# A change to a kernel

A Trainium2 kernel in raw Bass. Each change is traced through the code before it is run; then its result is given, and at the end why.

## The inputs

From the reference program:

~~~python
kernel_name = 'mk_adaln_attn_ffn_d1_seqx_r8_6647e6'
~~~

The reference program's inputs, by name, type and shape:

~~~text
x: float32 [4, 256, 128]
fside_Bx1x1024x16_0: float32 [4, 1, 128, 16]
cond_1024: float32 [4, 128]
L0_cond_W: float32 [128, 128]
L0_cond_fc_bias: float32 [128]
L0_attn_Wq: float32 [128, 1024]
L0_attn_Wkv: float32 [128, 2048]
L0_attn_Wo: float32 [1024, 128]
L0_attn_bo: float32 [128]
L0_attn_rel_emb: float32 [129, 64]
L0_cond2_W_z: float32 [128, 128]
L0_cond2_U_z: float32 [128, 128]
L0_cond2_C_z: float32 [128, 128]
L0_cond2_b_z: float32 [128]
L0_cond2_W_r: float32 [128, 128]
L0_cond2_U_r: float32 [128, 128]
L0_cond2_C_r: float32 [128, 128]
L0_cond2_b_r: float32 [128]
L0_cond2_W: float32 [128, 128]
L0_cond2_U: float32 [128, 128]
L0_cond2_C: float32 [128, 128]
L0_cond2_b: float32 [128]
L0_ffn_gate_w: float32 [8, 128]
L0_ffn_w_gate: float32 [8, 64, 128]
L0_ffn_w_up: float32 [8, 64, 128]
L0_ffn_w_down: float32 [8, 128, 64]
~~~

## The kernel

This version passes the check below. Parts that the changes do not touch are left out, as marked.

~~~python
from contextlib import ExitStack
import concourse.bass as bass
from concourse import mybir
F32 = mybir.dt.float32
F16 = mybir.dt.float16
BF16 = mybir.dt.bfloat16
U32 = mybir.dt.uint32
ALU = mybir.AluOpType
ACT = mybir.ActivationFunctionType
B, T, D = 4, 256, 128
RANK = 16
HEADS, DH = 16, 64
PAIRS = HEADS // 2
INNER = HEADS * DH
POS = 64
CH = 64
NCH = T // CH
GROUPS = NCH * B
RW = 2 * T
EB = 2 * POS + 4
FILL = (RW - EB) // 2
EW = T + CH - 1
SCALE = DH ** -0.5
EXPERTS, HID = 8, 64
LOWEST = 3.0e38
SPLIT = 4096.0
PERIOD = 16
BLOCK = PERIOD // 2
EARLY = 5
OVERLAP = GROUPS - EARLY
WIDE_BESIDE, WIDE = 54, 60
FILLER = 512
TOK = 128
TILES = B * T // TOK
TILE_STEPS = 14
TILE_MAIN = (4, 5, 6, 7, 8, 11, 12)
STEPS_TILE = TOK // B
def build(nc, x, side, cond, w_cond, fc_bias, wq, wkv, wo, bo, rel,
          w_z, u_z, c_z, b_z, w_r, u_r, c_r, b_r, w_c, u_c, c_c, b_c,
          gate_w, w_gate, w_up, w_down, out):
    with ExitStack() as ctx:
        def sb(name, shape, dt=F32):
            return ctx.enter_context(nc.sbuf_tensor(name, shape, dt))
        def sem(name):
            return ctx.enter_context(nc.semaphore(name))
        bank = [ctx.enter_context(nc.psum_tensor(f"bank{i}", [128, 512], F32)) for i in range(8)]
        skew = nc.dram_tensor("skew", (PAIRS, 128, EW), F32, kind="Internal").ap()
# ... lines 48 to 61 left out
        wu = sb("wu", [128, 3, D])
# ... lines 63 to 76 left out
        vbias = sb("vbias", [128, 3, B])
# ... lines 78 to 87 left out
        rsum = sb("rsum", [128, PAIRS])
        rinv = sb("rinv", [128, PAIRS])
        o_sb = sb("o_sb", [128, PAIRS, DH])
        oT = sb("oT", [128, PAIRS, CH])
        x1T = sb("x1T", [128, T, B])
        up32 = sb("up32", [128, D])
        parts = sb("parts", [128, 2, 3, D], BF16)
        uw = sb("uw", [128, 2, 2, 3, D], BF16)
        uc = sb("uc", [128, D])
        trz = sb("trz", [128, 2, 2, B])
        st = {n: sb(n, [128, 2, WIDE if dt == F16 or n == "q8" else B], dt) for n, dt in (
            ("hh", F32), ("d8", F32), ("q8", F32),
            ("b1", F16), ("b8", F32), ("b2", F16), ("z8", F32), ("g1", F16), ("g8", F32), ("g2", F16))}
        hist = x_nat[:, :, :].rearrange("p a d -> p (a d)").rearrange("p (t b) -> p t b", b=B)
        hs = sb("hs", [128, B, STEPS_TILE])
        xs = sb("xs", [128, B, STEPS_TILE])
        lg = sb("lg", [128, EXPERTS])
        top = sb("top", [128, 8])
        idx = sb("idx", [128, 8], U32)
# ... lines 107 to 110 left out
        zeros = sb("zeros", [128, 512], F16)
# ... lines 112 to 133 left out
        t_done, pt_ready, pv_done, o_ready = sem("t_done"), sem("pt_ready"), sem("pv_done"), sem("o_ready")
        rinv_ready = sem("rinv_ready")
        ot_done, oT_ready, wo_done, x1_ready = sem("ot_done"), sem("oT_ready"), sem("wo_done"), sem("x1_ready")
        u_self = sem("u_self")
        gru_init = sem("gru_init")
        bits_set, seed_ok = sem("bits_set"), sem("seed_ok")
        rz_pre, c_pre = sem("rz_pre"), sem("c_pre")
        trz_ok, hh_ok = sem("trz_ok"), sem("hh_ok")
        q8_ok = sem("q8_ok")
        b1_ok, b8_ok, b2_ok, z8_ok = sem("b1_ok"), sem("b8_ok"), sem("b2_ok"), sem("z8_ok")
        g1_ok, g8_ok, g2_ok, d8_ok = sem("g1_ok"), sem("g8_ok"), sem("g2_ok"), sem("d8_ok")
        hist_ok = sem("hist_ok")
        hs_ok, xs_ok, th_ok, rwt_ok, aT_ok = sem("hs_ok"), sem("xs_ok"), sem("th_ok"), sem("rwt_ok"), sem("aT_ok")
        lg_done, g_done, u_done, at_done, y_done = sem("lg_done"), sem("g_done"), sem("u_done"), sem("at_done"), sem("y_done")
        lg_ok, top_ok, idx_ok, idxf_ok, mask_ok = sem("lg_ok"), sem("top_ok"), sem("idx_ok"), sem("idxf_ok"), sem("mask_ok")
        gm_ok, sg_ok, um_ok, ah_ok, y_ok = sem("gm_ok"), sem("sg_ok"), sem("um_ok"), sem("ah_ok"), sem("y_ok")
        stored = sem("stored")
        block = ctx.enter_context(nc.Block())
        col = lambda v: v.rearrange("(p a) -> p a", a=1)
        def due(k, lag):
            for back in range(2):
                if (k + PERIOD * back - lag) % 2 == 0 and 0 <= k + PERIOD * back - lag < PERIOD:
                    return (k + PERIOD * back - lag) // 2, back
            return None
        def periods(engine, body):
            none = ((False, False), (False, False))
            body(0, ((True, True), (False, False)), (), False)
            with engine.Fori(1, OVERLAP - 1) as i:
                body(i, ((True, True), (True, True)), (), False)
            body(OVERLAP - 1, ((True, False), (True, True)), (), False)
            body(OVERLAP, ((False, False), (True, False)), (), False)
            body(OVERLAP + 1, none, ((0, 0), (1, 0)), False)
            with engine.Fori(OVERLAP + 2, T // PERIOD - 1) as i:
                body(i, none, ((1, 1), (0, 0), (1, 0)), False)
            body(T // PERIOD - 1, none, ((1, 1), (0, 0)), True)
        def tiles_at(i, k, tiles):
            for j, back in tiles:
                step = k + PERIOD * back - BLOCK * j
                if 0 <= step < TILE_STEPS:
                    yield 2 * (i - back - OVERLAP - 1) + j, step
        def e_bank(u, beside):
            return bank[3] if beside else bank[u % 2]
        def s_bank(u, beside):
            return bank[4] if beside else bank[2 + u % 2]
        def o_bank(u, beside):
            return bank[6 + u % 2] if beside else bank[4 + u % 2]
        def rz_cols(k, gate=0, n=2 * B):
            at = (k % BLOCK * 2 + gate) * B
            return bank[k // BLOCK][:, at:at + n]
        def c_cols(k, n=B):
            return bank[2][:, k * B:k * B + n]
        def kqv_bank(n):
            return bank[2 + n % KQV_BANKS]
        def kqv_out(item, src, copy):
            kind, a, s = item
            if kind == "k":
                return copy(kT[:, 2 * s:2 * s + 2, a, :], src[:, :].rearrange("p (b n) -> p b n", b=2))
            if kind == "q":
                return copy(qT[:, :, 2 * s:2 * s + 2, a, :], src[:, :].rearrange("p (b c n) -> p c b n", b=2, c=NCH))
            return copy(v_sb[:, a // 2, 4 * s:4 * s + 4, a % 2, :], src[:, :].rearrange("p (h d) -> p h d", h=4))
        @block.sync
        def _(sp):
            sp.dma_start(x_nat[:, :, :], x.rearrange("b (a p) d -> p (b a) d", p=128)).then_inc(ld["x"], 16)
            sp.dma_start(f_nat[:, :, :], side.rearrange("b a p r -> p (b a) r")).then_inc(ld["cond"], 16)
            for e in range(2):
                sp.dma_start(rel_nat[:, e, :], rel[0:128, :]).then_inc(ld["rel"], 16)
                sp.dma_start(rel_end[e * DH:(e + 1) * DH, 0:1], rel[2 * POS:2 * POS + 1, :].rearrange("a d -> d a")).then_inc(ld["rel"], 16)
                sp.dma_start(rel_end[e * DH:(e + 1) * DH, 1:2], rel[0:1, :].rearrange("a d -> d a")).then_inc(ld["rel"], 16)
            sp.dma_start(wo_sb[:, :, :], wo.rearrange("(u p) d -> p u d", p=128)).then_inc(ld["att"], 16)
            for k, vec in enumerate((bo, b_r, b_z, b_c)):
                sp.dma_start(cols[:, k + 1:k + 2], col(vec)).then_inc(ld["gru"], 16)
            sp.dma_start(gate_nat[:, :], gate_w).then_inc(ld["ffn"], 16)
            for j, w_ in enumerate((w_gate, w_up)):
                sp.dma_start(ffn_nat[:, j, :].rearrange("p (a d) -> p a d", a=4),
                              w_.rearrange("e n d -> (e n) d").rearrange("(a p) d -> p a d", p=128)).then_inc(ld["ffn"], 16)
            sp.dma_start(ffn_nat[:, 2, :].rearrange("p (e n) -> p e n", e=EXPERTS),
                          w_down.rearrange("e d n -> d e n")).then_inc(ld["ffn"], 16)
            for k, (w_, u_, c_) in enumerate(((w_r, u_r, c_r), (w_z, u_z, c_z), (w_c, u_c, c_c))):
                sp.dma_start(wc[:, k, :], c_).then_inc(ld["gru"], 16)
                sp.dma_start(wx[:, k, :], w_).then_inc(ld["gru"], 16)
                sp.dma_start(wu[:, k, :], u_).then_inc(ld["gru"], 16)
            def skew_unit(g, u):
                sp.wait_ge(e_ready, g * PAIRS + u + 1)
                sp.dma_start(skew[u], e_sb[:, u % 4, bass.ds(T - CH - (g // B) * CH, EW)]).then_inc(e_stored[u], 16)
            def unskew_unit(g, u):
                sp.wait_ge(e_stored[u], g * 16 + 16)
                src = skew[u]
                src = bass.AP(tensor=src.tensor, offset=src.offset + CH - 1, ap=[[CH * EW, 2], [EW - 1, CH], [1, T]])
                sp.dma_start(pos[:, u, :], src).then_inc(pos_in[u], 16)
            def skew_group(g):
                for u in range(PAIRS + 1):
                    if u < PAIRS:
                        skew_unit(g, u)
                    if u:
                        unskew_unit(g, u - 1)
            skew_group(0)
            with sp.Fori(0, GROUPS - 1) as i:
                skew_group(i + 1)
            with sp.Fori(0, TILES) as i:
                row = sp.snap(i * STEPS_TILE)
                sp.wait_ge(y_ok, i + 1)
                sp.dma_start(out[:, bass.ds(row, STEPS_TILE), :], y_out[:, :]).then_inc(stored, 16)
            sp.wait_ge(stored, 16 * TILES)
        @block.gpsimd
        def _(pool):
            pool.memset(ident[:, :], 0.0).then_inc(consts, 1)
            pool.memset(flip[:, :], 0.0).then_inc(consts, 1)
            pool.memset(qa[:, :, :], 0.0).then_inc(consts, 1)
            pool.memset(qb[:, :, :], 0.0).then_inc(consts, 1)
            for e in range(EXPERTS):
                pool.memset(iota[:, e:e + 1], float(e))
            pool.memset(rext[:, :], 0.0).then_inc(consts, 1)
            pool.memset(zeros[:, :], 0.0).then_inc(zeros_ok, 1)
            pool.memset(hist_pad[:, :], 0.0).then_inc(hist_ok, 2)
            pool.wait_ge(consts, 5)
            pool.affine_select(out=ident[:, :], in_=ident[:, :], compare_op=ALU.not_equal, fill=1.0,
                               base=0, pattern=[[-1, 128]], channel_multiplier=1).then_inc(consts, 1)
            pool.affine_select(out=flip[:, :], in_=flip[:, :], compare_op=ALU.not_equal, fill=1.0,
                               base=-127, pattern=[[1, 128]], channel_multiplier=1).then_inc(consts, 1)
            def stage(dst, ready, used, g, u, first):
                n = g * PAIRS + u
                if not (first and u < 2):
                    pool.wait_ge(used, n - 1)
                for e in range(2):
                    h = slice(e * DH, (e + 1) * DH)
                    ins = pool.tensor_copy(dst[h, u % 2, e * CH:(e + 1) * CH], qT2[h, bass.ds(n * CH, CH)])
                ins.then_inc(ready, 1)
            qT2 = qT[:, :, :, :, :].rearrange("p c b h n -> p (c b h n)")
            pool.wait_ge(kqv_act, PAIRS)
            pool.wait_ge(kqv_dve, PAIRS)
            for u in range(PAIRS):
                stage(qa, qa_ready, qr_done, 0, u, True)
            def both(i, u):
                stage(qa, qa_ready, qr_done, i + 1, u, False)
            for u in range(PAIRS):
                both(0, u)
                stage(qb, qb_ready, qk_done, 0, u, True)
            with pool.Fori(1, EARLY) as i:
                for u in range(PAIRS):
                    both(i, u)
                    stage(qb, qb_ready, qk_done, i, u, False)
            pool.wait_ge(qb_ready, EARLY * PAIRS)
            def period(i, groups, tiles, last):
                g, (there, ahead) = i + EARLY, groups[0]
                for k in range(PERIOD):
                    if there and k % 2 == 0:
                        u = k // 2
                        pool.wait_ge(hist_ok, i * PERIOD + k + 2)
                        stage(qb, qb_ready, qk_done, g, u, False)
                        if ahead:
                            stage(qa, qa_ready, qr_done, g + 1, u, False)
                            pool.wait_ge(qa_ready, (g + 1) * PAIRS + u + 1)
                        pool.wait_ge(qb_ready, g * PAIRS + u + 1)
                    pool.wait_ge(d8_ok, i * PERIOD + k + 2)
                    pool.tensor_copy(hist[:, bass.ds(i * PERIOD + k, 1), :], st["d8"][:, k % 2:k % 2 + 1, :]).then_inc(hist_ok, 1)
            periods(pool, period)
        @block.tensor
        def _(pe):
            mm = pe.matmul
            pe.wait_ge(consts, 7)
            pe.wait_ge(ld["x"], 16)
# ... lines 295 to 316 left out
            def positions(g, u, first, beside=False):
# ... lines 318 to 321 left out
                elif not (first and u < 2):
                    pe.wait_ge(e_ready, n - 1)
                mm(e_bank(u, beside)[:, 0:EB], qa[:, u % 2, :], rext[:, :], start=True, stop=True).then_inc(qr_done, 1)
            def scores(g, u, first, beside=False):
                n = g * PAIRS + u
# ... lines 327 to 341 left out
            def values(g, u, beside=False):
                n = g * PAIRS + u
                pe.wait_ge(pt_ready, n + 1)
                for r in range(2):
                    ins = mm(o_bank(u, beside)[:, T:T + 128], pt_sb[:, u % 2, r * 128:(r + 1) * 128],
                             v2[:, bass.ds((((g % B) * PAIRS + u) * 2 + r) * 128, 128)], start=(r == 0), stop=(r == 1))
                ins.then_inc(pv_done, 1)
# ... lines 349 to 356 left out
            def project(g, units, beside=False):
                if units[0] == 0:
                    pe.wait_ge(oT_ready, g * 4 + 4)
                for u in units:
                    ins = mm(bank[5 if beside else 7][:, 0:CH], wo_sb[:, u, :], oT[:, u, :], start=(u == 0), stop=(u == PAIRS - 1))
                if units[-1] == PAIRS - 1:
                    ins.then_inc(wo_done, 1)
# ... lines 364 to 423 left out
            project(EARLY - 1, range(PAIRS))
            x1f = x1T[:, :, :].rearrange("p t b -> p (t b)")
            pe.wait_ge(x1_ready, EARLY)
            pe.wait_ge(e_ready, (EARLY + 1) * PAIRS)
            pe.wait_ge(zeros_ok, 1)
            for k in range(3):
                ins = mm(bank[k][:, :], uw[:, 0, 0, 0, :], zeros[:, :], start=True, stop=True)
            ins.then_inc(bits_set, 1)
            def inputs(i, block, gate):
                x_ = x1T[:, bass.ds(i * PERIOD + block * BLOCK, BLOCK), :]
                if gate < 2:
                    o_ = bank[block][:, 0:BLOCK * 2 * B].rearrange("p (t g b) -> p t g b", g=2, b=B)[:, :, gate, :]
                else:
                    o_ = bank[2][:, block * BLOCK * B:(block + 1) * BLOCK * B].rearrange("p (t b) -> p t b", b=B)
                mm(o_, wx[:, gate, :], x_, start=False, stop=True, skip_group_check=True)
            pe.wait_ge(seed_ok, 1)
            for gate in range(3):
                inputs(0, 0, gate)
            pe.wait_ge(gru_init, 5)
            def tile_product(tau, step, main):
                hflat = hs[:, :, :].rearrange("p b t -> p (b t)")
                n = 2 * step + main
                if n == 2:
                    pe.wait_ge(hs_ok, tau + 1)
                    mm(bank[3][:, 0:EXPERTS], hflat, gateT[:, :], start=True, stop=True).then_inc(lg_done, 1)
                if 9 <= n < 17:
                    j, q = divmod(n - 9, 4)
# ... lines 451 to 469 left out
            WO = {8: (0, 1), 9: (2,), 10: (3, 4), 11: (5,), 12: (6, 7)}
            def first_window(i, k, groups, tiles, last):
                for back, (there, ahead) in enumerate(groups):
                    g = i + EARLY - back
                    if there and due(k, 4) and due(k, 4)[1] == back:
                        transpose_p(g, due(k, 4)[0], False, True)
                        if ahead:
                            positions(g + 1, due(k, 4)[0], False, True)
                    if there and due(k, 5) and due(k, 5)[1] == back:
                        values(g, due(k, 5)[0], True)
                if groups[1][0] and k == 5:
                    pe.wait_ge(x1_ready, i + EARLY - 1)
                    heads_apart(i + EARLY - 1, True, (0, 2))
                for tau, step in tiles_at(i, k, tiles):
                    tile_product(tau, step, 0)
            def main_window(i, k, groups, tiles, last):
                g = i + EARLY
                if groups[1][0] and k == 6:
                    heads_apart(g - 1, True, (4, 6))
                if groups[1][0] and k in WO:
                    project(g - 1, WO[k], True)
                if groups[0][0] and k % 2:
                    scores(g, k // 2, False, True)
                for tau, step in tiles_at(i, k, tiles):
                    tile_product(tau, step, 1)
                if not groups[0][0]:
                    free = bank[1 - k // BLOCK] if k not in (1, 9) else bank[3] if groups[1][0] else bank[7]
                    n = FILLER // 2 if any(s_ in TILE_MAIN for _, s_ in tiles_at(i, k, tiles)) else FILLER
                    mm(free[:, 0:n], uw[:, 0, 0, 0, :], zeros[:, 0:n], start=(k in (1, 9)), stop=True, skip_group_check=True)
                if k == 2:
                    pe.wait_ge(seed_ok, 2 * i + 2)
                    inputs(i, 1, 0)
                    inputs(i, 1, 1)
                if k == 4:
                    inputs(i, 1, 2)
                if k == 14 and not last:
                    pe.wait_ge(seed_ok, 2 * i + 3)
                    pe.wait_ge(x1_ready, READY(i))
                    inputs(i + 1, 0, 0)
                    inputs(i + 1, 0, 2)
                if k == 15 and not last:
                    inputs(i + 1, 0, 1)
            def READY(i):
                return ((i + 1) // 4 + 1) * 4
            def period(i, groups, tiles, last):
                for k in range(PERIOD):
                    t = i * PERIOD + k
                    now, before = k % 2, 1 - k % 2
                    n = WIDE_BESIDE if groups[0][0] else WIDE
                    def product(out_, gate, use, operand, low):
                        for j in range(3 - low):
                            ins = mm(out_, uw[:, gate, use, j, :], operand, start=False, stop=True, skip_group_check=True)
                        return ins
                    for use, name, ok in ((1, "b", (b1_ok, b2_ok)), (0, "g", (g1_ok, g2_ok))):
                        if name == "g":
                            first_window(i, k, groups, tiles, last)
                        for low in range(2):
                            pe.wait_ge(ok[low], t + 1)
                            for gate in range(2):
                                ins = product(rz_cols(k, gate, n), gate, use, st[f"{name}{low + 1}"][:, before, 0:n], low)
                    ins.then_inc(rz_pre, 1)
                    main_window(i, k, groups, tiles, last)
                    pe.wait_ge(q8_ok, t + 1)
                    mm(c_cols(k, n), uc[:, :], st["q8"][:, now, 0:n], start=False, stop=True, skip_group_check=True).then_inc(c_pre, 1)
            periods(pe, period)
            for step in range(TILE_STEPS):
                for main in range(2):
                    tile_product(TILES - 1, step, main)
        @block.scalar
        def _(act):
# ... lines 540 to 547 left out
            act.wait_ge(setup_pe, 3)
            cp(wT[:, :], bank[2][:, 0:128]).then_inc(setup_act, 1)
            act.wait_ge(setup_pe, 4)
            cp(fT[:, :, :].rearrange("p b n -> p (b n)"), bank[3][0:RANK, :]).then_inc(setup_act, 1)
            act.wait_ge(setup_dve, 3)
            for b in range(B):
# ... lines 554 to 557 left out
            act.wait_ge(consts, 5)
            cp(rext[:, 2:EB - 2], bank[3][:, 0:128]).then_inc(setup_act, 1)
            def move_e(g, u, first, beside=False):
                n = g * PAIRS + u
                act.wait_ge(qr_done, n + 1)
                if not (first and u < 4):
                    act.wait_ge(e_stored[(u - 4) % PAIRS], 16 * g + (16 if u >= 4 else 0))
                cp(e_sb[:, u % 4, FILL:FILL + EB], e_bank(u, beside)[:, 0:EB])
                ends, row = e_bank(u, beside)[:, 0:2], e_sb[:, u % 4, 0:2]
                cp(bass.AP(tensor=row.tensor, offset=row.offset, ap=[row.ap[0], [FILL + EB, 2], [1, FILL]]),
                   bass.AP(tensor=ends.tensor, offset=ends.offset, ap=[ends.ap[0], [EB - 1, 2], [0, FILL]])).then_inc(e_ready, 1)
            def exps(g, u, first):
                n = g * PAIRS + u
# ... lines 571 to 575 left out
            def move_pt(g, u):
                act.wait_ge(t_done, g * PAIRS + u + 1)
                cp(pt_sb[:, u % 2, :], o_bank(u, True)[:, 0:T]).then_inc(pt_ready, 1)
# ... lines 579 to 591 left out
            for j in range(3):
                act.wait_ge(setup_pe, 11 + j)
                cp(ffnT[:, j, :], bank[2 + j][:, :]).then_inc(setup_act, 1)
            def unit_stages(g, u, first, before):
                exps(g, u, first)
                move_e(g + 1, u, False)
                if u == 2 and before:
                    project(g - 1)
# ... lines 600 to 605 left out
            def tile_stage(tau, step, early):
                part = bass.ds(tau * STEPS_TILE, STEPS_TILE)
                if (step, early) == (0, False):
                    act.wait_ge(hist_ok, tau * STEPS_TILE + STEPS_TILE + 2)
                    act.activation(hs[:, :, :], hist[:, part, :].rearrange("p t b -> p b t"), ACT.Copy,
                                   scale=0.5 / SPLIT).then_inc(hs_ok, 1)
                if (step, early) == (1, True):
                    cp(xs[:, :, :], x1T[:, part, :].rearrange("p t b -> p b t")).then_inc(xs_ok, 1)
                if (step, early) == (3, True):
                    act.wait_ge(top_ok, tau + 1)
                    act.activation(rw[:, :], top[:, 0:1], ACT.Tanh, scale=0.5).then_inc(rwt_ok, 1)
                if (step, early) == (7, True):
                    act.wait_ge(gm_ok, tau + 1)
                    act.activation(th[:, :, :], gm[:, :, :], ACT.Tanh, scale=0.5).then_inc(th_ok, 1)
                if (step, early) == (10, False):
                    act.wait_ge(at_done, tau + 1)
                    cp(aT[:, :, :].rearrange("p a n -> p (a n)"), bank[7][:, :]).then_inc(aT_ok, 1)
            def period(i, groups, tiles, last):
                g = i + EARLY
                for k in range(PERIOD):
                    for back, (there, ahead) in enumerate(groups):
                        if there and due(k, 3) and due(k, 3)[1] == back:
                            exps(g - back, due(k, 3)[0], False)
                        if there and back == 1 and k == 8:
                            project(g - 1, True)
                    for tau, step in tiles_at(i, k, tiles):
                        tile_stage(tau, step, True)
                    t = i * PERIOD + k
                    now = k % 2
                    act.wait_ge(rz_pre, t + 1)
                    act.activation(trz[:, now, :, :].rearrange("p g b -> p (g b)"), rz_cols(k), ACT.Tanh, scale=0.5).then_inc(trz_ok, 1)
                    for back, (there, ahead) in enumerate(groups):
                        if there and ahead and due(k, 5) and due(k, 5)[1] == back:
                            move_e(g - back + 1, due(k, 5)[0], False, True)
                    for back in range(2):
                        if groups[back][0] and due(k, 4) and due(k, 4)[1] == back:
                            move_pt(g - back, due(k, 4)[0])
                    for tau, step in tiles_at(i, k, tiles):
                        tile_stage(tau, step, False)
                    act.wait_ge(c_pre, t + 1)
                    act.activation(st["hh"][:, now, :], c_cols(k), ACT.Tanh).then_inc(hh_ok, 1)
            periods(act, period)
            for step in range(TILE_STEPS):
                for early in (True, False):
                    tile_stage(TILES - 1, step, early)
        @block.vector
        def _(dve):
            cp = dve.tensor_copy
            dve.wait_ge(setup_pe, 1)
            cp(xT[:, 0:512], bank[0][:, :]).then_inc(setup_dve, 1)
            dve.wait_ge(setup_pe, 3)
            cp(xT[:, 512:1024], bank[1][:, :])
            dve.wait_ge(setup_act, 1)
            cp(condT[:, :], bank[2][:, 128:128 + B]).then_inc(setup_dve, 1)
            dve.wait_ge(setup_dve, 2)
            dve.tensor_scalar(ybias[:, :], condT[:, :], cols[:, 0:1], None, ALU.add).then_inc(setup_dve, 1)
            dve.wait_ge(setup_pe, 5)
            dve.wait_ge(setup_act, 1)
# ... lines 664 to 666 left out
            ins.then_inc(setup_dve, 2)
            dve.wait_ge(consts, 5)
            dve.wait_ge(ld["rel"], 96)
            dve.tensor_scalar(rext[:, 0:2], rext[:, 0:2], rel_end[:, 0:1], None, ALU.add).then_inc(setup_dve, 1)
            dve.tensor_scalar(rext[:, EB - 2:EB], rext[:, EB - 2:EB], rel_end[:, 1:2], None, ALU.add).then_inc(setup_dve, 1)
            def split_u(j):
                k, step = divmod(j, 6)
                if k == 2:
                    return dve.tensor_scalar(uc[:, :], wu[:, 2, :], 0.25 / SPLIT, None, ALU.mult)
                if j:
                    dve.wait_ge(u_self, j)
                if step == 0:
                    ins = cp(parts[:, k, 0, :], wu[:, k, :])
                elif step == 1:
                    ins = dve.tensor_tensor(up32[:, :], wu[:, k, :], parts[:, k, 0, :], ALU.subtract)
                elif step == 2:
                    ins = cp(parts[:, k, 1, :], up32[:, :])
                elif step == 3:
                    ins = dve.tensor_tensor(parts[:, k, 2, :], up32[:, :], parts[:, k, 1, :], ALU.subtract)
                else:
                    use, scale = ((0, 0.5), (1, -0.25))[step - 4]
                    ins = dve.tensor_scalar(uw[:, k, use, :, :], parts[:, k, :, :], scale / SPLIT, None, ALU.mult)
                ins.then_inc(u_self, 1)
                return ins
            dve.wait_ge(ld["gru"], 208)
            for n, item in enumerate(KQV):
                if n % 2 == 1 and n // 2 < 13:
                    split_u(n // 2)
                if n % 2 == 1:
                    dve.wait_ge(kqv_pe, n + 1)
                    kqv_out(item, kqv_bank(n), cp).then_inc(kqv_dve, 1)
            dve.wait_ge(setup_pe, 14)
            cp(gateT[:, :], bank[5][:, 0:EXPERTS]).then_inc(setup_dve, 1)
            for k in range(3):
                dve.tensor_scalar(vbias[:, k, :], bank[5][:, 16 + 4 * k:20 + 4 * k], cols[:, 2 + k:3 + k], None,
                                  ALU.add).then_inc(setup_dve, 1)
            for n, ok in (("b1", b1_ok), ("b2", b2_ok), ("g1", g1_ok), ("g2", g2_ok), ("d8", d8_ok)):
                dve.memset(st[n][:, :, :], 0.0).then_inc(ok, 1)
            dve.memset(st["q8"][:, :, :], 0.0)
            dve.memset(st["b8"][:, 1, :], 0.0).then_inc(gru_init, 5)
            def scores(g, u, first, beside=False):
                n = g * PAIRS + u
                dve.wait_ge(qk_done, n + 1)
# ... lines 710 to 713 left out
                dve.tensor_tensor_reduce(out=s_sb[:, u % 2, :], in0=s_bank(u, beside)[:, 0:T], in1=pos[:, u, :], scale=-SCALE,
                                         scalar=LOWEST, op0=ALU.add, op1=ALU.min, accum_out=nmax[:, u:u + 1]).then_inc(s_ready, 1)
            def invert(u):
                dve.reciprocal(rinv[:, u:u + 1], rsum[:, u:u + 1]).then_inc(rinv_ready, 1)
            def move_pt(g, u, first):
                n = g * PAIRS + u
                dve.wait_ge(t_done, n + 1)
                if not (first and u < 2):
                    dve.wait_ge(pv_done, n - 1)
                cp(pt_sb[:, u % 2, :], o_bank(u, False)[:, 0:T]).then_inc(pt_ready, 1)
                invert(u)
            def normalize(g, u, first, beside=False, heads=(0, 1)):
                n = g * PAIRS + u
                if heads[0] == 0:
                    dve.wait_ge(pv_done, n + 1)
                    dve.wait_ge(rinv_ready, n + 1)
                if heads[0] == 0 and u % 4 == 0 and not first:
                    dve.wait_ge(ot_done, 2 * g - 1 + u // 4)
                for e in heads:
                    h = slice(e * CH, (e + 1) * CH)
                    ins = dve.tensor_scalar(o_sb[h, u, :], o_bank(u, beside)[h, T + e * DH:T + (e + 1) * DH], rinv[h, u:u + 1],
                                            None, ALU.mult)
                if heads[-1] == 1:
                    ins.then_inc(o_ready, 1)
            def residual(g, beside=False):
                dve.wait_ge(wo_done, g + 1)
                dve.scalar_tensor_tensor(x1f[:, bass.DynSlice((g // B) * CH * B + g % B, CH, B)], bank[5 if beside else 7][:, 0:CH],
                                         cols[:, 1:2], xT[:, bass.ds((g % B) * T + (g // B) * CH, CH)], ALU.add, ALU.add).then_inc(x1_ready, 1)
            def unit_stages(g, u, first, before):
                scores(g, u, first)
                if u >= 1:
# ... lines 745 to 757 left out
                for u in range(PAIRS):
                    unit_stages(i, u, False, True)
            move_pt(EARLY - 1, PAIRS - 1, False)
            for u in (PAIRS - 2, PAIRS - 1):
                normalize(EARLY - 1, u, False)
            residual(EARLY - 1)
            def seed(block):
                cp(bank[block][:, 0:BLOCK * 2 * B].rearrange("p (t c) -> p t c", t=BLOCK),
                   vbias[:, 0:2, :].rearrange("p g b -> p (g b)").unsqueeze(1).broadcast_to([128, BLOCK, 2 * B]))
                cp(bank[2][:, block * BLOCK * B:(block + 1) * BLOCK * B].rearrange("p (t b) -> p t b", b=B),
                   vbias[:, 2:3, :].broadcast_to([128, BLOCK, B])).then_inc(seed_ok, 1)
            dve.wait_ge(gru_init, 5)
            dve.wait_ge(bits_set, 1)
            seed(0)
            def tile_stage(tau, step):
                m3 = mask[:, :].unsqueeze(2).broadcast_to([128, EXPERTS, HID])
                pre = lambda k: bank[k][:, :].rearrange("p (e n) -> p e n", e=EXPERTS)
                if step == 1:
                    dve.wait_ge(lg_done, tau + 1)
                    cp(lg[:, :], bank[3][:, 0:EXPERTS]).then_inc(lg_ok, 1)
                if step == 2:
                    dve.wait_ge(lg_ok, tau + 1)
                    dve.memset(pad[:, 2:3], 0.0)
                    dve.max(top[:, :], lg[:, :]).then_inc(top_ok, 1)
                if step == 3:
                    dve.wait_ge(top_ok, tau + 1)
                    dve.memset(pad[:, 3:4], 0.0)
                    dve.max_index(idx[:, :], top[:, :], lg[:, :]).then_inc(idx_ok, 1)
                if step == 4:
                    dve.wait_ge(idx_ok, tau + 1)
                    cp(idxf[:, :], idx[:, 0:1])
                    dve.wait_ge(rwt_ok, tau + 1)
                    dve.tensor_scalar(rw2[:, :], rw[:, :], 0.5, 0.5, ALU.mult, ALU.add).then_inc(idxf_ok, 1)
                    dve.wait_ge(idxf_ok, tau + 1)
                    dve.tensor_scalar(mask[:, :], iota[:, :], idxf[:, :], rw2[:, :], ALU.is_equal, ALU.mult).then_inc(mask_ok, 1)
                if step == 6:
                    dve.wait_ge(mask_ok, tau + 1)
                    dve.wait_ge(g_done, tau + 1)
                    dve.tensor_tensor(gm[:, :, :], pre(4), m3, ALU.mult).then_inc(gm_ok, 1)
                if step == 7:
                    dve.wait_ge(th_ok, tau + 1)
                    dve.scalar_tensor_tensor(sg[:, :, :], th[:, :, :], 1.0, gm[:, :, :], ALU.add, ALU.mult).then_inc(sg_ok, 1)
                if step == 8:
                    dve.wait_ge(u_done, tau + 1)
                    dve.tensor_tensor(um[:, :, :], pre(5), m3, ALU.mult).then_inc(um_ok, 1)
                if step == 9:
                    dve.wait_ge(sg_ok, tau + 1)
                    dve.wait_ge(um_ok, tau + 1)
                    dve.scalar_tensor_tensor(act_h[:, :, :], sg[:, :, :], 0.5, um[:, :, :], ALU.mult, ALU.mult).then_inc(ah_ok, 1)
                if step == 13:
                    dve.wait_ge(y_done, tau + 1)
                    if type(tau) is not int or tau > 0:
                        dve.wait_ge(stored, tau * 16)
                    cp(y_out[:, :], bank[6][:, 0:D]).then_inc(y_ok, 1)
            def window(i, k, groups, tiles, last):
                g = i + EARLY
                for lag in (5, 6, 3, 2):
                    for back in range(2):
                        if not groups[back][0] or not due(k, lag) or due(k, lag)[1] != back:
                            continue
                        u = due(k, lag)[0]
                        if lag == 2:
                            scores(g - back, u, False, True)
                        elif lag == 3:
                            dve.wait_ge(p_ready, (g - back) * PAIRS + u + 1)
                            invert(u)
                        else:
                            normalize(g - back, u, False, True, (lag - 5,))
                if groups[1][0] and k == 13:
                    residual(g - 1, True)
                for tau, step in tiles_at(i, k, tiles):
                    tile_stage(tau, step)
                if k == 1 or (k == 9 and not last):
                    seed(0 if k == 9 else 1)
            def period(i, groups, tiles, last):
                for k in range(PERIOD):
                    window(i, k, groups, tiles, last)
                    t = i * PERIOD + k
                    now, before = k % 2, 1 - k % 2
                    s = {n: a[:, now, 0:B] for n, a in st.items()}
                    tr, tz = trz[:, now, 0, :], trz[:, now, 1, :]
                    d8 = st["d8"][:, before, :]
                    stt = dve.scalar_tensor_tensor
                    dve.wait_ge(trz_ok, t + 1)
                    dve.wait_ge(d8_ok, t + 1)
                    stt(s["q8"], tr, 1.0, d8, ALU.add, ALU.mult).then_inc(q8_ok, 1)
                    stt(s["b1"], tz, -1.0, d8, ALU.add, ALU.mult).then_inc(b1_ok, 1)
                    stt(s["b8"], tz, -1.0, d8, ALU.add, ALU.mult).then_inc(b8_ok, 1)
                    dve.tensor_scalar(s["z8"], tz, 1.0, SPLIT, ALU.add, ALU.mult).then_inc(z8_ok, 1)
                    dve.wait_ge(b8_ok, t + 1)
                    dve.tensor_tensor(s["b2"], s["b8"], s["b1"], ALU.subtract).then_inc(b2_ok, 1)
                    dve.wait_ge(hh_ok, t + 1)
                    dve.wait_ge(z8_ok, t + 1)
                    dve.tensor_tensor(s["g1"], s["z8"], s["hh"], ALU.mult).then_inc(g1_ok, 1)
                    dve.tensor_tensor(s["g8"], s["z8"], s["hh"], ALU.mult).then_inc(g8_ok, 1)
                    dve.wait_ge(g8_ok, t + 1)
                    dve.tensor_tensor(s["g2"], s["g8"], s["g1"], ALU.subtract).then_inc(g2_ok, 1)
                    dve.wait_ge(hist_ok, t + 1)
                    stt(s["d8"], s["b8"], -0.5, s["g8"], ALU.mult, ALU.add).then_inc(d8_ok, 1)
            periods(dve, period)
            for step in range(TILE_STEPS):
                tile_stage(TILES - 1, step)
KQV = [("q", a, s) for a in range(PAIRS) for s in range(2)] + [("k", a, s) for a in range(PAIRS) for s in range(2)] \
    + [("v", a, s) for a in range(B * T // 128) for s in range(2)]
KQV_BANKS = 6
FIRST_E = tuple(range(19, 19 + 3 * PAIRS, 3))
KQV_ACT = (len(KQV) + 1) // 2
KQV_DVE = len(KQV) // 2
SETUP_ACT = 10
SETUP_DVE = 11
_INS = ['x', 'fside_Bx1x1024x16_0', 'cond_1024', 'L0_cond_W', 'L0_cond_fc_bias', 'L0_attn_Wq', 'L0_attn_Wkv', 'L0_attn_Wo',
# ... lines 869 to 871 left out
def kernel(**inputs):
# ... lines 873 to 878 left out
    for name in _INS:
        a = _np.ascontiguousarray(inputs[name])
        arrays[f"in_{name}"] = a
        args.append(nc.dram_tensor(f"in_{name}", a.shape, _mybir.dt.from_np(a.dtype), kind="ExternalInput").ap())
    out = nc.dram_tensor("out", (B, T, D), _mybir.dt.float32, kind="ExternalOutput").ap()
# ... lines 884 to 887 left out
~~~

## The check

Each version is built for the chip and then run in the instruction-level simulator with its race detector on. The run must end, and the outputs must be finite and agree with the reference within bounds. A version can fail by a data race, a semaphore race, a deadlock, NaN or inf, wrong values, a read of memory that it has not written, or a refusal by the build. The simulator fills memory that was never written with NaN and refuses most reads of bytes that still belong to an earlier tile.

## Change 1, to the kernel above

~~~diff
--- before.py
+++ after.py
@@ -91,13 +91,14 @@
         oT = sb("oT", [128, PAIRS, CH])
         x1T = sb("x1T", [128, T, B])
         up32 = sb("up32", [128, D])
-        parts = sb("parts", [128, 2, 3, D], BF16)
-        uw = sb("uw", [128, 2, 2, 3, D], BF16)
+        parts = sb("parts", [128, 3, D], BF16)
+        uw = sb("uw", [128, 3, D], BF16)
+        u32 = sb("u32", [128, 2, D])
         uc = sb("uc", [128, D])
         trz = sb("trz", [128, 2, 2, B])
-        st = {n: sb(n, [128, 2, WIDE if dt == F16 or n == "q8" else B], dt) for n, dt in (
+        st = {n: sb(n, [128, 2, WIDE if dt == F16 or n in ("q8", "g8", "d8") else B], dt) for n, dt in (
             ("hh", F32), ("d8", F32), ("q8", F32),
-            ("b1", F16), ("b8", F32), ("b2", F16), ("z8", F32), ("g1", F16), ("g8", F32), ("g2", F16))}
+            ("b1", F16), ("b8", F32), ("b2", F16), ("z8", F32), ("g8", F32))}
         hist = x_nat[:, :, :].rearrange("p a d -> p (a d)").rearrange("p (t b) -> p t b", b=B)
         hs = sb("hs", [128, B, STEPS_TILE])
         xs = sb("xs", [128, B, STEPS_TILE])
@@ -137,11 +138,11 @@
         u_self = sem("u_self")
         gru_init = sem("gru_init")
         bits_set, seed_ok = sem("bits_set"), sem("seed_ok")
-        rz_pre, c_pre = sem("rz_pre"), sem("c_pre")
-        trz_ok, hh_ok = sem("trz_ok"), sem("hh_ok")
+        r_pre, z_pre, c_pre = sem("r_pre"), sem("z_pre"), sem("c_pre")
+        tr_ok, tz_ok, hh_ok = sem("tr_ok"), sem("tz_ok"), sem("hh_ok")
         q8_ok = sem("q8_ok")
         b1_ok, b8_ok, b2_ok, z8_ok = sem("b1_ok"), sem("b8_ok"), sem("b2_ok"), sem("z8_ok")
-        g1_ok, g8_ok, g2_ok, d8_ok = sem("g1_ok"), sem("g8_ok"), sem("g2_ok"), sem("d8_ok")
+        g8_ok, d8_ok = sem("g8_ok"), sem("d8_ok")
         hist_ok = sem("hist_ok")
         hs_ok, xs_ok, th_ok, rwt_ok, aT_ok = sem("hs_ok"), sem("xs_ok"), sem("th_ok"), sem("rwt_ok"), sem("aT_ok")
         lg_done, g_done, u_done, at_done, y_done = sem("lg_done"), sem("g_done"), sem("u_done"), sem("at_done"), sem("y_done")
@@ -177,11 +178,8 @@
             return bank[4] if beside else bank[2 + u % 2]
         def o_bank(u, beside):
             return bank[6 + u % 2] if beside else bank[4 + u % 2]
-        def rz_cols(k, gate=0, n=2 * B):
-            at = (k % BLOCK * 2 + gate) * B
-            return bank[k // BLOCK][:, at:at + n]
-        def c_cols(k, n=B):
-            return bank[2][:, k * B:k * B + n]
+        def pre_cols(gate, k, n=B):
+            return bank[gate][:, k * B:k * B + n]
         def kqv_bank(n):
             return bank[2 + n % KQV_BANKS]
         def kqv_out(item, src, copy):
@@ -285,7 +283,7 @@
                             pool.wait_ge(qa_ready, (g + 1) * PAIRS + u + 1)
                         pool.wait_ge(qb_ready, g * PAIRS + u + 1)
                     pool.wait_ge(d8_ok, i * PERIOD + k + 2)
-                    pool.tensor_copy(hist[:, bass.ds(i * PERIOD + k, 1), :], st["d8"][:, k % 2:k % 2 + 1, :]).then_inc(hist_ok, 1)
+                    pool.tensor_copy(hist[:, bass.ds(i * PERIOD + k, 1), :], st["d8"][:, k % 2:k % 2 + 1, 0:B]).then_inc(hist_ok, 1)
             periods(pool, period)
         @block.tensor
         def _(pe):
@@ -427,14 +425,11 @@
             pe.wait_ge(e_ready, (EARLY + 1) * PAIRS)
             pe.wait_ge(zeros_ok, 1)
             for k in range(3):
-                ins = mm(bank[k][:, :], uw[:, 0, 0, 0, :], zeros[:, :], start=True, stop=True)
+                ins = mm(bank[k][:, :], uw[:, 0, :], zeros[:, :], start=True, stop=True)
             ins.then_inc(bits_set, 1)
             def inputs(i, block, gate):
                 x_ = x1T[:, bass.ds(i * PERIOD + block * BLOCK, BLOCK), :]
-                if gate < 2:
-                    o_ = bank[block][:, 0:BLOCK * 2 * B].rearrange("p (t g b) -> p t g b", g=2, b=B)[:, :, gate, :]
-                else:
-                    o_ = bank[2][:, block * BLOCK * B:(block + 1) * BLOCK * B].rearrange("p (t b) -> p t b", b=B)
+                o_ = bank[gate][:, block * BLOCK * B:(block + 1) * BLOCK * B].rearrange("p (t b) -> p t b", b=B)
                 mm(o_, wx[:, gate, :], x_, start=False, stop=True, skip_group_check=True)
             pe.wait_ge(seed_ok, 1)
             for gate in range(3):
@@ -493,20 +488,22 @@
                 for tau, step in tiles_at(i, k, tiles):
                     tile_product(tau, step, 1)
                 if not groups[0][0]:
-                    free = bank[1 - k // BLOCK] if k not in (1, 9) else bank[3] if groups[1][0] else bank[7]
                     n = FILLER // 2 if any(s_ in TILE_MAIN for _, s_ in tiles_at(i, k, tiles)) else FILLER
-                    mm(free[:, 0:n], uw[:, 0, 0, 0, :], zeros[:, 0:n], start=(k in (1, 9)), stop=True, skip_group_check=True)
+                    mm(bank[2][:, 0:n], uw[:, 0, :], zeros[:, 0:n], start=False, stop=True, skip_group_check=True)
+                if k == 4:
+                    inputs(i, 1, 2)
+                if k == 15 and not last:
+                    inputs(i + 1, 0, 2)
+            def gate_inputs(i, k, last):
                 if k == 2:
                     pe.wait_ge(seed_ok, 2 * i + 2)
                     inputs(i, 1, 0)
+                if k == 3:
                     inputs(i, 1, 1)
-                if k == 4:
-                    inputs(i, 1, 2)
                 if k == 14 and not last:
                     pe.wait_ge(seed_ok, 2 * i + 3)
                     pe.wait_ge(x1_ready, READY(i))
                     inputs(i + 1, 0, 0)
-                    inputs(i + 1, 0, 2)
                 if k == 15 and not last:
                     inputs(i + 1, 0, 1)
             def READY(i):
@@ -516,21 +513,24 @@
                     t = i * PERIOD + k
                     now, before = k % 2, 1 - k % 2
                     n = WIDE_BESIDE if groups[0][0] else WIDE
-                    def product(out_, gate, use, operand, low):
-                        for j in range(3 - low):
-                            ins = mm(out_, uw[:, gate, use, j, :], operand, start=False, stop=True, skip_group_check=True)
-                        return ins
-                    for use, name, ok in ((1, "b", (b1_ok, b2_ok)), (0, "g", (g1_ok, g2_ok))):
-                        if name == "g":
-                            first_window(i, k, groups, tiles, last)
-                        for low in range(2):
-                            pe.wait_ge(ok[low], t + 1)
-                            for gate in range(2):
-                                ins = product(rz_cols(k, gate, n), gate, use, st[f"{name}{low + 1}"][:, before, 0:n], low)
-                    ins.then_inc(rz_pre, 1)
+                    NR, NZ, NC = B, B, B
+                    pe.wait_ge(b1_ok, t + 1)
+                    for j in range(3):
+                        mm(pre_cols(0, k, n), uw[:, j, :], st["b1"][:, before, 0:n], start=False, stop=True, skip_group_check=True)
+                    pe.wait_ge(b2_ok, t + 1)
+                    for j in range(2):
+                        mm(pre_cols(0, k, n), uw[:, j, :], st["b2"][:, before, 0:n], start=False, stop=True, skip_group_check=True)
+                    gate_inputs(i, k, last)
+                    first_window(i, k, groups, tiles, last)
+                    pe.wait_ge(g8_ok, t + 1)
+                    mm(pre_cols(0, k, NR), u32[:, 0, :], st["g8"][:, before, 0:NR], start=False, stop=True,
+                       skip_group_check=True).then_inc(r_pre, 1)
+                    pe.wait_ge(d8_ok, t + 1)
+                    mm(pre_cols(1, k, NZ), u32[:, 1, :], st["d8"][:, before, 0:NZ], start=False, stop=True,
+                       skip_group_check=True).then_inc(z_pre, 1)
                     main_window(i, k, groups, tiles, last)
                     pe.wait_ge(q8_ok, t + 1)
-                    mm(c_cols(k, n), uc[:, :], st["q8"][:, now, 0:n], start=False, stop=True, skip_group_check=True).then_inc(c_pre, 1)
+                    mm(pre_cols(2, k, NC), uc[:, :], st["q8"][:, now, 0:NC], start=False, stop=True, skip_group_check=True).then_inc(c_pre, 1)
             periods(pe, period)
             for step in range(TILE_STEPS):
                 for main in range(2):
@@ -632,8 +632,10 @@
                         tile_stage(tau, step, True)
                     t = i * PERIOD + k
                     now = k % 2
-                    act.wait_ge(rz_pre, t + 1)
-                    act.activation(trz[:, now, :, :].rearrange("p g b -> p (g b)"), rz_cols(k), ACT.Tanh, scale=0.5).then_inc(trz_ok, 1)
+                    act.wait_ge(r_pre, t + 1)
+                    act.activation(trz[:, now, 0, :], pre_cols(0, k, B), ACT.Tanh, scale=0.5).then_inc(tr_ok, 1)
+                    act.wait_ge(z_pre, t + 1)
+                    act.activation(trz[:, now, 1, :], pre_cols(1, k, B), ACT.Tanh, scale=0.5).then_inc(tz_ok, 1)
                     for back, (there, ahead) in enumerate(groups):
                         if there and ahead and due(k, 5) and due(k, 5)[1] == back:
                             move_e(g - back + 1, due(k, 5)[0], False, True)
@@ -643,7 +645,7 @@
                     for tau, step in tiles_at(i, k, tiles):
                         tile_stage(tau, step, False)
                     act.wait_ge(c_pre, t + 1)
-                    act.activation(st["hh"][:, now, :], c_cols(k), ACT.Tanh).then_inc(hh_ok, 1)
+                    act.activation(st["hh"][:, now, :], pre_cols(2, k), ACT.Tanh).then_inc(hh_ok, 1)
             periods(act, period)
             for step in range(TILE_STEPS):
                 for early in (True, False):
@@ -670,27 +672,27 @@
             dve.tensor_scalar(rext[:, 0:2], rext[:, 0:2], rel_end[:, 0:1], None, ALU.add).then_inc(setup_dve, 1)
             dve.tensor_scalar(rext[:, EB - 2:EB], rext[:, EB - 2:EB], rel_end[:, 1:2], None, ALU.add).then_inc(setup_dve, 1)
             def split_u(j):
-                k, step = divmod(j, 6)
-                if k == 2:
+                if j == 0:
                     return dve.tensor_scalar(uc[:, :], wu[:, 2, :], 0.25 / SPLIT, None, ALU.mult)
-                if j:
-                    dve.wait_ge(u_self, j)
-                if step == 0:
-                    ins = cp(parts[:, k, 0, :], wu[:, k, :])
-                elif step == 1:
-                    ins = dve.tensor_tensor(up32[:, :], wu[:, k, :], parts[:, k, 0, :], ALU.subtract)
-                elif step == 2:
-                    ins = cp(parts[:, k, 1, :], up32[:, :])
-                elif step == 3:
-                    ins = dve.tensor_tensor(parts[:, k, 2, :], up32[:, :], parts[:, k, 1, :], ALU.subtract)
+                if j < 3:
+                    return dve.tensor_scalar(u32[:, j - 1, :], wu[:, j - 1, :], 0.5 / SPLIT, None, ALU.mult)
+                if j > 3:
+                    dve.wait_ge(u_self, j - 3)
+                if j == 3:
+                    ins = cp(parts[:, 0, :], wu[:, 0, :])
+                elif j == 4:
+                    ins = dve.tensor_tensor(up32[:, :], wu[:, 0, :], parts[:, 0, :], ALU.subtract)
+                elif j == 5:
+                    ins = cp(parts[:, 1, :], up32[:, :])
+                elif j == 6:
+                    ins = dve.tensor_tensor(parts[:, 2, :], up32[:, :], parts[:, 1, :], ALU.subtract)
                 else:
-                    use, scale = ((0, 0.5), (1, -0.25))[step - 4]
-                    ins = dve.tensor_scalar(uw[:, k, use, :, :], parts[:, k, :, :], scale / SPLIT, None, ALU.mult)
+                    ins = dve.tensor_scalar(uw[:, :, :], parts[:, :, :], -0.25 / SPLIT, None, ALU.mult)
                 ins.then_inc(u_self, 1)
                 return ins
             dve.wait_ge(ld["gru"], 208)
             for n, item in enumerate(KQV):
-                if n % 2 == 1 and n // 2 < 13:
+                if n % 2 == 1 and n // 2 < 8:
                     split_u(n // 2)
                 if n % 2 == 1:
                     dve.wait_ge(kqv_pe, n + 1)
@@ -700,7 +702,7 @@
             for k in range(3):
                 dve.tensor_scalar(vbias[:, k, :], bank[5][:, 16 + 4 * k:20 + 4 * k], cols[:, 2 + k:3 + k], None,
                                   ALU.add).then_inc(setup_dve, 1)
-            for n, ok in (("b1", b1_ok), ("b2", b2_ok), ("g1", g1_ok), ("g2", g2_ok), ("d8", d8_ok)):
+            for n, ok in (("b1", b1_ok), ("b2", b2_ok), ("g8", g8_ok), ("d8", d8_ok)):
                 dve.memset(st[n][:, :, :], 0.0).then_inc(ok, 1)
             dve.memset(st["q8"][:, :, :], 0.0)
             dve.memset(st["b8"][:, 1, :], 0.0).then_inc(gru_init, 5)
@@ -761,14 +763,14 @@
             for u in (PAIRS - 2, PAIRS - 1):
                 normalize(EARLY - 1, u, False)
             residual(EARLY - 1)
-            def seed(block):
-                cp(bank[block][:, 0:BLOCK * 2 * B].rearrange("p (t c) -> p t c", t=BLOCK),
-                   vbias[:, 0:2, :].rearrange("p g b -> p (g b)").unsqueeze(1).broadcast_to([128, BLOCK, 2 * B]))
-                cp(bank[2][:, block * BLOCK * B:(block + 1) * BLOCK * B].rearrange("p (t b) -> p t b", b=B),
-                   vbias[:, 2:3, :].broadcast_to([128, BLOCK, B])).then_inc(seed_ok, 1)
+            def seed(block, gate):
+                return cp(bank[gate][:, block * BLOCK * B:(block + 1) * BLOCK * B].rearrange("p (t b) -> p t b", b=B),
+                          vbias[:, gate:gate + 1, :].broadcast_to([128, BLOCK, B]))
             dve.wait_ge(gru_init, 5)
             dve.wait_ge(bits_set, 1)
-            seed(0)
+            seed(0, 0)
+            seed(0, 1)
+            seed(0, 2).then_inc(seed_ok, 1)
             def tile_stage(tau, step):
                 m3 = mask[:, :].unsqueeze(2).broadcast_to([128, EXPERTS, HID])
                 pre = lambda k: bank[k][:, :].rearrange("p (e n) -> p e n", e=EXPERTS)
@@ -827,8 +829,6 @@
                     residual(g - 1, True)
                 for tau, step in tiles_at(i, k, tiles):
                     tile_stage(tau, step)
-                if k == 1 or (k == 9 and not last):
-                    seed(0 if k == 9 else 1)
             def period(i, groups, tiles, last):
                 for k in range(PERIOD):
                     window(i, k, groups, tiles, last)
@@ -836,22 +836,29 @@
                     now, before = k % 2, 1 - k % 2
                     s = {n: a[:, now, 0:B] for n, a in st.items()}
                     tr, tz = trz[:, now, 0, :], trz[:, now, 1, :]
-                    d8 = st["d8"][:, before, :]
+                    d8 = st["d8"][:, before, 0:B]
                     stt = dve.scalar_tensor_tensor
-                    dve.wait_ge(trz_ok, t + 1)
+                    dve.wait_ge(tr_ok, t + 1)
                     dve.wait_ge(d8_ok, t + 1)
                     stt(s["q8"], tr, 1.0, d8, ALU.add, ALU.mult).then_inc(q8_ok, 1)
+                    seeds = k == 1 or (k == 9 and not last)
+                    if seeds:
+                        seed(0 if k == 9 else 1, 0)
+                    dve.wait_ge(tz_ok, t + 1)
+                    dve.tensor_scalar(s["z8"], tz, 1.0, SPLIT, ALU.add, ALU.mult).then_inc(z8_ok, 1)
+                    stt(s["b8"], tz, -1.0, d8, ALU.add, ALU.mult).then_inc(b8_ok, 1)
                     stt(s["b1"], tz, -1.0, d8, ALU.add, ALU.mult).then_inc(b1_ok, 1)
-                    stt(s["b8"], tz, -1.0, d8, ALU.add, ALU.mult).then_inc(b8_ok, 1)
-                    dve.tensor_scalar(s["z8"], tz, 1.0, SPLIT, ALU.add, ALU.mult).then_inc(z8_ok, 1)
+                    if seeds:
+                        seed(0 if k == 9 else 1, 1)
                     dve.wait_ge(b8_ok, t + 1)
+                    dve.wait_ge(b1_ok, t + 2)
                     dve.tensor_tensor(s["b2"], s["b8"], s["b1"], ALU.subtract).then_inc(b2_ok, 1)
                     dve.wait_ge(hh_ok, t + 1)
                     dve.wait_ge(z8_ok, t + 1)
-                    dve.tensor_tensor(s["g1"], s["z8"], s["hh"], ALU.mult).then_inc(g1_ok, 1)
                     dve.tensor_tensor(s["g8"], s["z8"], s["hh"], ALU.mult).then_inc(g8_ok, 1)
-                    dve.wait_ge(g8_ok, t + 1)
-                    dve.tensor_tensor(s["g2"], s["g8"], s["g1"], ALU.subtract).then_inc(g2_ok, 1)
+                    if seeds:
+                        seed(0 if k == 9 else 1, 2).then_inc(seed_ok, 1)
+                    dve.wait_ge(g8_ok, t + 2)
                     dve.wait_ge(hist_ok, t + 1)
                     stt(s["d8"], s["b8"], -0.5, s["g8"], ALU.mult, ALU.add).then_inc(d8_ok, 1)
             periods(dve, period)
~~~

### Trace

1. The hunks, in order.
- Buffers: `parts` and `uw` become [128,3,D]; new `u32` [128,2,D] fp32; `g8` and `d8` widen to WIDE = 60; `g1`, `g2` go.
- Semaphores: `r_pre`, `z_pre`, `tr_ok`, `tz_ok` replace `rz_pre`, `trz_ok`; `g1_ok`, `g2_ok` go.
- `pre_cols(gate, k, n)`: gate g sits in `bank[g]`, columns 4k..4k+n.
- Pool's copy reads `d8[..., 0:B]`.
- The bit-setting matmul uses `uw[:, 0, :]`; `inputs` writes `bank[gate]`, columns 32·block..32·block+32.
- The filler always goes to `bank[2][:, 0:n]` with `start=False`; inputs of gates 0 and 1 move to `gate_inputs`.
- PE `period`: five wide matmuls into bank 0, then narrow fp32 matmuls for r, z, c.
- ACT: two Tanh reads, banks 0 and 1.
- DVE: `split_u` has 8 steps; `g8` is memset with `g8_ok`; `seed(block, gate)` is issued three times inside `period`.

2. Setup. `split_u(0..2)` write `uc` and `u32` with no increment; j = 3..7 increment `u_self` to 1..5 and wait for j−3 = 1..4, each the previous step. `n // 2 < 8` covers j = 0..7. PE first reads `u32` after `gru_init` 5, raised by a later DVE instruction, the same path that covered `uc`. `uw` is read after `x1_ready >= EARLY`. All are written before use.

3. Counts with the new memsets. `g8_ok` is 1 after the memset and t+2 after step t. PE waits `g8_ok >= t+1` for slot `before`; DVE waits t+2 before `d8` reads `s["g8"]`. `b1_ok >= t+2` is step t's write. `d8_ok >= t+1` covers `d8[before]`. `gru_init` is still one increment of 5. `seed_ok` is 1 after setup, 2i+2 after k=1 of period i, 2i+3 after k=9, matching `gate_inputs`. The DVE seeds at k=1 and k=9 precede the PE waits at k=2 and k=14, so no wait cycle forms.

4. Arithmetic. d8 = −0.5·b8 + g8, so r's term 0.5·U·d8 = −0.25·U·b8 + 0.5·U·g8: `uw` at −0.25/SPLIT on b1, b2 and `u32[:, 0]` at 0.5/SPLIT on g8. z takes `u32[:, 1]` on d8 directly. Gate order r, z, c agrees with the DMA loop. The values are consistent.

5. Is the bank 0 seed ordered against PE? At step t with k=1, `seed(1, 0)` writes bank 0 columns 32..63 after `tr_ok >= t+1`, hence after the matmul raising `r_pre`, and after ACT's read. The Trainium skill, page "TensorE: Matmul & The Clock Gate", states that matmuls complete in program order, so step t's wide writes (columns 4..63) are done. Step t+1's wide writes wait `b1_ok >= t+2`, raised by the b1 instruction issued after the seed on the DVE queue. No explicit wait names the seed, but a later DVE instruction's completion gates the writes. Issuing b1 behind the seed closes this one as well as queue order can.

6. Bank 1 seed. `seed(·, 1)` follows `tz_ok >= t+1`. The next PE write to bank 1 is the z matmul of t+1, behind `b2_ok >= t+2`, raised after that seed. `inputs(i, 1, 1)` at k=3 is behind `seed_ok >= 2i+2`. ACT's next bank 1 read waits `z_pre`. Ordered on both sides.

7. Bank 2 seed, k=1 of period i, t = 16i+1. DVE order:
- `wait_ge(hh_ok, t+1)`
- `tensor_tensor(s["g8"], ...).then_inc(g8_ok, 1)` brings `g8_ok` to t+2
- `seed(1, 2).then_inc(seed_ok, 1)` writes bank 2 columns 32..63
- `stt(s["d8"], ...).then_inc(d8_ok, 1)` brings `d8_ok` to t+2

Earlier accesses: the c matmul and filler of step t precede `c_pre`, then `hh_ok`. Later ones: PE step t+1 (k=2) waits `seed_ok >= 2i+2` in `gate_inputs`, and again `d8_ok >= t+2` before `main_window` and its filler. At k=9, step k=10 has no `seed_ok` wait, but `pe.wait_ge(d8_ok, t + 1)` stands before the filler, and d8 follows the seed. The filler over columns 0..255 or 0..511 is thus behind the seed.

8. Filler against ACT's bank 2 read. ACT reads `pre_cols(2, k)` at step t and raises `hh_ok`. The filler of t+1 is behind `g8_ok >= t+2`, and g8 waited `hh_ok >= t+1`. ACT's next read waits `c_pre`, raised by a later matmul. The filler adds zero; the bits of all 512 columns were set by the `start=True` matmul over `bank[k][:, :]`, and no printed `start=True` hits banks 0–2 afterwards. `inputs(·, ·, 2)` in `main_window` has the same cover.

9. Wide writes of step t+1 against ACT's r read of step t. They wait `b1_ok >= t+2`; b1 follows `tz_ok >= t+1`, and DVE earlier waited `tr_ok >= t+1`. The read is finished.

10. `gate_inputs` writing bank 1 against ACT's z read. At k=3, `inputs(i, 1, 1)` runs after `b2_ok >= t+1`, behind `tz_ok >= t`. ACT's read for step t waits `z_pre`, later on PE. At k=15 the same holds; `x1_ready` and `seed_ok` were waited at k=14. Block 0's columns 0..31 were last read at k=7 and seeded at k=9. Bank 0 inputs at k=2 and k=14 sit between the b1 wait and `r_pre`.

11. Do the wide writes spoil unseeded columns? Columns 4..59 of b1 and b2 stay zero from the memset. In period 0, step 0 writes bank 0 columns 0..53, adding zero onto the zeros of the bit-setting matmul. At k=15, columns 60..119 are within the bank. Since the seed at k=1 overwrites 32..63 before `inputs` at k=2, and steps 8..15 read them afterwards, nothing is lost. With `last`, no k=9 seed and no next inputs occur.

12. Slot reuse in SBUF. DVE writes `g8[now]` at t; PE last read that slot at t−1, before `r_pre`, then `tr_ok >= t`. PE's new read of `d8[before]` at t precedes `z_pre`; DVE rewrites that slot at t+1 after `tz_ok >= t+2`. `trz[now]` is rewritten at t+2 behind `r_pre`, `z_pre`, which follow `b2_ok` and `d8_ok` of t+1. On DVE, `d8` reads `b8` behind the `b8_ok` wait; b2 now waits for b1 explicitly. Pool's slice `0:B` matches `hist`'s [128,1,4].

13. Legality and banks. The fp32 matmuls `u32` × `g8`/`d8` have both operands fp32 in SBUF, 128×128 by 128×4, output in PSUM. The seeds write fp32 to PSUM from SBUF. SBUF shrinks overall. With `beside=True` the printed attention code uses banks 3–7 only; `tile_product`, `heads_apart` and `transpose_p` are partly left out, and their printed consumers read banks 3–7. The PSUM page of the Trainium skill warns that two engines on one bank collide even at disjoint columns; steps 5–10 checked banks 0–2 on that basis.

14. Weighing. No fault certain on any schedule was found. The riskiest new access is `seed(0, 0)` at k=9 against the wide bank 0 writes of k=10, closed only by `pe.wait_ge(b1_ok, t + 1)` on a later DVE instruction; next is the filler in bank 2 at k=10, closed by `pe.wait_ge(d8_ok, t + 1)`. A race report there is possible, but the forecast is a pass.

Verdict before the run: it passes the check (chance of passing: 66 in 100).

### Result

The version passed the check. It also gave the right result on a Trainium2 chip.

## Why change 1 passed

A near version failed with a data race:

~~~text
PsumBankConflict: PSUM bank conflict (core 0): Activation READ(bank0) and the earlier PE WRITE(bank0) both use PSUM bank 0, partitions 0-31, and nothing orders them: the earlier instruction is PE instruction #408 and engine Activation is only synchronized with PE instructions through #407.
Prior Instruction I-2323 :  PE Matmult wait:S[d8_ok]>=1 out=[dt.float32@bank0_set+4:[[512, 128], [1, 4]]] in=[dt.float32@d8_set+60:[[120, 128], [1, 4]], dt.float32@u32_set+128:[[256, 128], [1, 128]]] start_tensor_calc=False stop_tensor_calc=True tile_size=(128, 128) tile_position=(0, 0)  update:S[z_pre]++1
[cut]
~~~

From that version to this one (the hunks that bear on the fault; 7 others are left out):

~~~diff
--- before.py
+++ after.py
@@ -179,9 +179,6 @@
         def o_bank(u, beside):
             return bank[6 + u % 2] if beside else bank[4 + u % 2]
-        def rz_cols(k, gate=0, n=2 * B):
-            at = (k % BLOCK * 2 + gate) * B
-            return bank[k // BLOCK][:, at:at + n]
-        def c_cols(k, n=B):
-            return bank[2][:, k * B:k * B + n]
+        def pre_cols(gate, k, n=B):
+            return bank[gate][:, k * B:k * B + n]
         def kqv_bank(n):
             return bank[2 + n % KQV_BANKS]
@@ -521,18 +517,19 @@
                     pe.wait_ge(b1_ok, t + 1)
                     for j in range(3):
-                        mm(rz_cols(k, 0, n), uw[:, j, :], st["b1"][:, before, 0:n], start=False, stop=True, skip_group_check=True)
+                        mm(pre_cols(0, k, n), uw[:, j, :], st["b1"][:, before, 0:n], start=False, stop=True, skip_group_check=True)
                     pe.wait_ge(b2_ok, t + 1)
                     for j in range(2):
-                        mm(rz_cols(k, 0, n), uw[:, j, :], st["b2"][:, before, 0:n], start=False, stop=True, skip_group_check=True)
+                        mm(pre_cols(0, k, n), uw[:, j, :], st["b2"][:, before, 0:n], start=False, stop=True, skip_group_check=True)
+                    gate_inputs(i, k, last)
                     first_window(i, k, groups, tiles, last)
                     pe.wait_ge(g8_ok, t + 1)
-                    mm(rz_cols(k, 0, NR), u32[:, 0, :], st["g8"][:, before, 0:NR], start=False, stop=True,
+                    mm(pre_cols(0, k, NR), u32[:, 0, :], st["g8"][:, before, 0:NR], start=False, stop=True,
                        skip_group_check=True).then_inc(r_pre, 1)
                     pe.wait_ge(d8_ok, t + 1)
-                    mm(rz_cols(k, 1, NZ), u32[:, 1, :], st["d8"][:, before, 0:NZ], start=False, stop=True,
+                    mm(pre_cols(1, k, NZ), u32[:, 1, :], st["d8"][:, before, 0:NZ], start=False, stop=True,
                        skip_group_check=True).then_inc(z_pre, 1)
                     main_window(i, k, groups, tiles, last)
                     pe.wait_ge(q8_ok, t + 1)
-                    mm(c_cols(k, NC), uc[:, :], st["q8"][:, now, 0:NC], start=False, stop=True, skip_group_check=True).then_inc(c_pre, 1)
+                    mm(pre_cols(2, k, NC), uc[:, :], st["q8"][:, now, 0:NC], start=False, stop=True, skip_group_check=True).then_inc(c_pre, 1)
             periods(pe, period)
             for step in range(TILE_STEPS):
@@ -637,7 +634,7 @@
                     now = k % 2
                     act.wait_ge(r_pre, t + 1)
-                    act.activation(trz[:, now, 0, :], rz_cols(k, 0, B), ACT.Tanh, scale=0.5).then_inc(tr_ok, 1)
+                    act.activation(trz[:, now, 0, :], pre_cols(0, k, B), ACT.Tanh, scale=0.5).then_inc(tr_ok, 1)
                     act.wait_ge(z_pre, t + 1)
-                    act.activation(trz[:, now, 1, :], rz_cols(k, 1, B), ACT.Tanh, scale=0.5).then_inc(tz_ok, 1)
+                    act.activation(trz[:, now, 1, :], pre_cols(1, k, B), ACT.Tanh, scale=0.5).then_inc(tz_ok, 1)
                     for back, (there, ahead) in enumerate(groups):
                         if there and ahead and due(k, 5) and due(k, 5)[1] == back:
~~~

The most fragile place is the new split of the r and z reads. ACT reads r after `act.wait_ge(r_pre, t + 1)` alone, while PE goes straight on to the z matmul that raises `z_pre`. Nothing orders the two. They are safe because `return bank[gate][:, k * B:k * B + n]` puts r in bank 0 and z in bank 1.

The near version kept `rz_cols`, which places both gates in `bank[k // BLOCK]`. Its message shows step 0: the matmul waits `d8_ok>=1`, reads `u32_set+128` and `d8_set+60`, writes four columns at `bank0_set+4` and raises `z_pre`. That is `rz_cols(k, 1, NZ)`, columns 4..7. The ACT instruction is cut from the message. It is likely the Tanh of `rz_cols(k, 0, B)`, columns 0..3, synchronized only through #407, likely the matmul raising `r_pre`.

The rule comes from the Trainium skill, page "PSUM — Partial Sum Buffer": two engines on one bank and quadrant collide even at disjoint columns. The message applies it. No chip run of the near version is shown (not run). In the original kernel `rz_cols` was protected by `ins.then_inc(rz_pre, 1)` on the last matmul of both gates, followed by a single Tanh read.

The trace in hindsight. Steps 5–10, checking each bank's accesses, hold, but the layout that decided it, gate g in `bank[g]`, was only noted in step 1. No step set ACT's r read against the z matmul of the same step, and step 14 ranked the seeds riskiest instead of crediting `bank[gate]`.

Step 11 is false in "adding zero onto the zeros of the bit-setting matmul": columns 0..31 of bank 0 already hold `seed(0, 0)` plus `inputs(0, 0, 0)`; only columns 32..53 hold those zeros.

Steps 8 and 13 rested on the left-out lines of `tile_product`, `heads_apart` and `transpose_p`.

The result settles the doubt of steps 5 and 14 for the checker: a wait on a later DVE instruction's semaphore was accepted as cover for the seeds.

To carry over. When one semaphore guarding a PSUM read is split into one per gate, list the matmuls PE issues after the earlier increment. Check that none writes the bank and quadrant the reader has just been released to read, whatever the columns, unless PE first waits for something that follows the read.
